# A change to a kernel

A Trainium2 kernel in Tile for eight cores. Each change is traced through the code before it is run; then its result is given, and at the end why.

## The inputs

From the reference program:

~~~python
kernel_name = 'mk_cond_seq_d2_seqx_r8_b96f96'
~~~

The reference program's inputs, by name, type and shape, before any split over the cores:

~~~text
x: bfloat16 [2, 512, 144]
cond_1152: bfloat16 [2, 144]
L0_cond_ln1_w: bfloat16 [144]
L0_cond_ln1_b: bfloat16 [144]
L0_cond_wq: bfloat16 [144, 144]
L0_cond_wk: bfloat16 [144, 144]
L0_cond_wv: bfloat16 [144, 144]
L0_cond_wo: bfloat16 [144, 144]
L0_cond_wo_b: bfloat16 [144]
L0_cond_ln2_w: bfloat16 [144]
L0_cond_ln2_b: bfloat16 [144]
L0_cond_fc1_w: bfloat16 [144, 576]
L0_cond_fc1_b: bfloat16 [576]
L0_cond_fc2_w: bfloat16 [576, 144]
L0_cond_fc2_b: bfloat16 [144]
L0_cond_ada_w: bfloat16 [144, 864]
L0_cond_ada_b: bfloat16 [864]
L1_cond_w_adaln: bfloat16 [144, 864]
L1_cond_b_adaln: bfloat16 [864]
L1_cond_w_qkv: bfloat16 [144, 432]
L1_cond_b_qkv: bfloat16 [432]
L1_cond_w_proj: bfloat16 [144, 144]
L1_cond_b_proj: bfloat16 [144]
L1_cond_w_gate: bfloat16 [144, 4]
L1_cond_w1: bfloat16 [4, 144, 576]
L1_cond_b1: bfloat16 [4, 576]
L1_cond_w2: bfloat16 [4, 576, 144]
L1_cond_b2: bfloat16 [4, 144]
~~~

## The kernel

This version passes the check below.

~~~python
from concourse import mybir, bass
BF = mybir.dt.bfloat16
FP = mybir.dt.float16
F32 = mybir.dt.float32
I32 = mybir.dt.int32
ACT = mybir.ActivationFunctionType
OP = mybir.AluOpType
AX = mybir.AxisListType
ENG = mybir.EngineType
D = 144
H = 16
HD = 9
HID = 576
C2 = 72
NE = 4
LNEXP = "natural_log_exp_and_others"
PAIRS = [(g, hf) for g in range(4) for hf in range(2)]
NSUB = 32
SHIFT = 60.0
RS_LIMIT = 1.0e30
WARM = (7, 0, 2, 1, 1, 1, 2)
def input_shard_spec():
    return {
        "x": ("core_a", None, None),
        "cond_1152": ("core_a", None),
    }
def kernel(tc, ins, outs):
    with (
        tc.tile_pool(name="cst", bufs=1) as cst,
        tc.tile_pool(name="wrk", bufs=2) as wrk,
        tc.tile_pool(name="pbuf", bufs=4) as pbuf,
        tc.tile_pool(name="pss", bufs=2, space=bass.MemoryType.PSUM) as pss,
        tc.tile_pool(name="pst", bufs=2, space=bass.MemoryType.PSUM) as pst,
        tc.tile_pool(name="psq", bufs=1, space=bass.MemoryType.PSUM) as psq,
        tc.tile_pool(name="psa", bufs=1, space=bass.MemoryType.PSUM) as psa,
    ):
        q_v = tc.nc.vector.snap(tc.nc.vector.partition_id() % 4)
        q_p = tc.nc.tensor.snap((tc.nc.tensor.partition_id() % 4) * 128)
        pa_ = tc.nc.scalar.partition_id()
        slots = [tc.nc.scalar.snap((pa_ // 4) * 4 + (pa_ + 1 + i) % 4) for i in range(3)]
        with tc.manual_schedule(engines={ENG.PE, ENG.DVE, ENG.Activation, ENG.Pool, ENG.SP}):
            body(tc, ins, outs, cst, wrk, pbuf, pss, pst, psq, psa, q_v, q_p, slots)
def body(tc, ins, outs, cst, wrk, pbuf, pss, pst, psq, psa, q_v, q_p, slots):
    nc = tc.nc
    out = outs[0]
    V, S, G, PE, SP = nc.vector, nc.scalar, nc.gpsimd, nc.tensor, nc.sync
    def T(shape, dt=FP, name=None):
        return cst.tile(shape, dt, name=name)
    def s_tile():
        return pss.tile([128, 1024], F32, name="s", tag="s")
    def st_tile(dt=F32):
        if dt == F32:
            return pst.tile([128, 512], F32, name="st", tag="st")
        return pst.tile([128, 1024], FP, name="sth", tag="st")
    def pq_tile():
        return psq.tile([128, 512], F32, name="pq", tag="pq")
    def acc_tile():
        return psa.tile([128, 512], F32, name="acc", tag="acc")
    row = lambda ap: ap.rearrange("(o n) -> o n", o=1)
    colv = lambda ap: ap.rearrange("(c p) -> p c", p=C2)
    k72 = lambda ap: ap.rearrange("(c p) n -> p c n", p=C2)
    def kr(c):
        return C2 + 1 if c == 0 else C2
    xall = T([128, 4, D], BF, name="xall")
    cT = T([C2, 2], BF, name="cT")
    ada0 = T([C2 + 1, 2, 6 * D], BF, name="ada0")
    ada1 = T([C2 + 1, 2, 6 * D], BF, name="ada1")
    wq0 = T([C2, 2, D], BF, name="wq0")
    wk0 = T([C2, 2, D], BF, name="wk0")
    wv0 = T([128, 2, D], BF, name="wv0")
    lnp = T([C2, 4, 2], BF, name="lnp")
    wo0 = T([C2 + 1, 2, D], BF, name="wo0")
    f1 = T([128, 2, HID], BF, name="f1")
    f2 = T([128, 5, D], BF, name="f2")
    wqkv = T([128, 2, 3 * D], BF, name="wqkv")
    wo1 = T([C2 + 1, 2, D], BF, name="wo1")
    wg = T([C2, 2, NE], BF, name="wg")
    w1 = T([128, 2, NE, HID], BF, name="w1")
    w2 = T([128, NE, 5, D], BF, name="w2")
    ident = T([128, 128], name="ident")
    G.memset(ident[:], 0.0)
    G.affine_select(
        out=ident[:], in_=ident[:], compare_op=OP.not_equal, fill=1.0, base=0, pattern=[[-1, 128]],
        channel_multiplier=1,
    )
    G.memset(f1[64:128].rearrange("p c n -> p (c n)").bitcast(F32), 0.0)
    G.memset(wqkv[64:128].rearrange("p c n -> p (c n)").bitcast(F32), 0.0)
    V.memset(wv0[64:128].rearrange("p c n -> p (c n)").bitcast(F32), 0.0)
    adw0 = k72(ins["L0_cond_ada_w"][:, :])
    SP.dma_start(out=xall[:], in_=ins["x"][0].rearrange("(p q) d -> p q d", q=4))
    S.dma_start(out=cT[:], in_=colv(ins["cond_1152"][0]))
    SP.dma_start(out=ada0[0:C2, :, 0 : 2 * D], in_=adw0[:, :, 0 : 2 * D])
    S.preload_act_table_set(LNEXP)
    SP.dma_start(out=lnp[:, 0, :], in_=colv(ins["L0_cond_ln1_w"][:]))
    SP.dma_start(out=ada0[C2 : C2 + 1, 0, :], in_=row(ins["L0_cond_ada_b"][:]))
    SP.dma_start(out=lnp[:, 1, :], in_=colv(ins["L0_cond_ln1_b"][:]))
    SP.dma_start(out=wk0[:], in_=k72(ins["L0_cond_wk"][:, :]))
    SP.dma_start(out=wq0[:], in_=k72(ins["L0_cond_wq"][:, :]))
    SP.dma_start(out=wv0[0:C2], in_=k72(ins["L0_cond_wv"][:, :]))
    SP.dma_start(out=ada0[0:C2, :, 2 * D :], in_=adw0[:, :, 2 * D :])
    SP.dma_start(out=lnp[:, 2, :], in_=colv(ins["L0_cond_ln2_w"][:]))
    SP.dma_start(out=lnp[:, 3, :], in_=colv(ins["L0_cond_ln2_b"][:]))
    SP.dma_start(out=wo0[0:C2], in_=k72(ins["L0_cond_wo"][:, :]))
    SP.dma_start(out=wo0[C2 : C2 + 1, 0, :], in_=row(ins["L0_cond_wo_b"][:]))
    SP.dma_start(out=f1[0:C2], in_=k72(ins["L0_cond_fc1_w"][:, :]))
    SP.dma_start(out=f1[C2 : C2 + 1, 0, :], in_=row(ins["L0_cond_fc1_b"][:]))
    SP.dma_start(out=f2[:, 0:4, :], in_=ins["L0_cond_fc2_w"][0:512, :].rearrange("(k p) n -> p k n", p=128))
    SP.dma_start(out=f2[0:64, 4, :], in_=ins["L0_cond_fc2_w"][512:576, :])
    SP.dma_start(out=f2[64:65, 4, :], in_=row(ins["L0_cond_fc2_b"][:]))
    SP.dma_start(out=ada1[0:C2], in_=k72(ins["L1_cond_w_adaln"][:, :]))
    SP.dma_start(out=ada1[C2 : C2 + 1, 0, :], in_=row(ins["L1_cond_b_adaln"][:]))
    SP.dma_start(out=wqkv[0:C2], in_=k72(ins["L1_cond_w_qkv"][:, :]))
    SP.dma_start(out=wqkv[C2 : C2 + 1, 0, :], in_=row(ins["L1_cond_b_qkv"][:]))
    SP.dma_start(out=wo1[0:C2], in_=k72(ins["L1_cond_w_proj"][:, :]))
    SP.dma_start(out=wo1[C2 : C2 + 1, 0, :], in_=row(ins["L1_cond_b_proj"][:]))
    SP.dma_start(out=wg[:], in_=k72(ins["L1_cond_w_gate"][:, :]))
    for e in range(NE):
        SP.dma_start(
            out=w2[:, e, 0:4, :], in_=ins["L1_cond_w2"][e, 0:512, :].rearrange("(k p) n -> p k n", p=128)
        )
    SP.dma_start(out=w2[0:64, :, 4, :], in_=ins["L1_cond_w2"][:, 512:576, :].rearrange("e p n -> p e n"))
    SP.dma_start(out=w2[64:65, :, 4, :], in_=ins["L1_cond_b2"][:, :].rearrange("(o e) n -> o e n", o=1))
    zt = T([128, 512], name="zt")
    V.memset(zt[:].bitcast(F32), 0.0)
    ident_one = T([128, 1], name="ident_one")
    V.memset(ident_one[:], 1.0)
    sc = T([C2 + 1, 2], name="sc")
    V.memset(sc[64 : C2 + 1, :], 1.0)
    hmask = T([128, 4, NSUB], name="hmask")
    G.memset(hmask[:], 1.0 / 3.0)
    G.affine_select(
        out=hmask[:], in_=hmask[:], compare_op=OP.is_ge, fill=0.0, base=0, pattern=[[-32, 4], [0, NSUB]],
        channel_multiplier=1,
    )
    G.affine_select(
        out=hmask[:], in_=hmask[:], compare_op=OP.is_ge, fill=0.0, base=HD - 1, pattern=[[32, 4], [0, NSUB]],
        channel_multiplier=-1,
    )
    bmask = T([128, 4], name="bmask")
    G.memset(bmask[:], 1.0)
    G.affine_select(
        out=bmask[:], in_=bmask[:], compare_op=OP.is_ge, fill=0.0, base=0, pattern=[[-32, 4]], channel_multiplier=1
    )
    G.affine_select(
        out=bmask[:], in_=bmask[:], compare_op=OP.is_ge, fill=0.0, base=31, pattern=[[32, 4]], channel_multiplier=-1
    )
    wkp = [T([128, 2, H, 32], BF, name="wkp%d" % l) for l in range(2)]
    wqp = [T([128, 2, H, 32], BF, name="wqp%d" % l) for l in range(2)]
    sB = T([C2 + 1, 2, 128], name="sB")
    eps = T([128, 2], F32, name="eps")
    V.memset(eps[:, 0:1], 1e-5)
    V.memset(eps[:, 1:2], 1e-6)
    z32 = lambda t: t[:].rearrange("p c h d -> p (c h d)").bitcast(F32)
    V.memset(z32(wkp[0]), 0.0)
    V.memset(wkp[0][64 : C2 + 1, 0, :, HD], 3.0)
    V.memset(wkp[0][64 : C2 + 1, 0, :, HD + 1], -3.0 * SHIFT)
    V.memset(wkp[0][64:C2, 0, :, HD : HD + 2], 0.0)
    G.memset(z32(wqp[0]), 0.0)
    G.memset(wqp[0][64 : C2 + 1, 0, :, HD + 1], 1.0)
    G.memset(wqp[0][64:C2, 0, :, HD + 1], 0.0)
    hT0 = T([128, 2, 512], name="hT0")
    def hpad(eng, t, c1=True):
        f32 = lambda ap: ap.bitcast(F32)
        eng.memset(f32(t[64:128, :, :].rearrange("p c n -> p (c n)")), 0.0)
        if c1:
            eng.memset(t[64 : C2 + 1, 0, :], 1.0)
    hpad(V, hT0)
    Ms = [T([128, 4, 4, 32], name="M%d" % l) for l in range(2)]
    for m_ in Ms:
        G.memset(m_[:].rearrange("p a b c -> p (a b c)").bitcast(F32), 0.0)
    xh = T([128, 4, D], name="xh")
    xown = T([128, 1, D], F32, name="xown")
    sl8 = T([C2, 8, 2], F32, name="sl8")
    V.memset(sl8[:], 0.0)
    V.tensor_copy(sl8[:, 6:7, 0:1], sl8[:, bass.ds(q_v, 1), 1:2])
    for i in range(3):
        S.copy(sl8[:, 7:8, 0:1], sl8[:, bass.ds(slots[i], 1), 1:2])
    mv = T([128, 4, 2], F32, name="mv0")
    rs0 = T([128, 4], F32, name="rs0")
    sts6 = T([128, 4, 6], F32, name="sts6")
    cc_ = T([C2, 2], F32, name="cc_")
    se = T([C2, 2], F32, name="se")
    V.tensor_scalar(out=cc_[:], in0=cT[:], scalar1=-80.0, scalar2=None, op0=OP.max)
    S.activation(se[:], cc_[:], ACT.Exp, scale=-1.0)
    V.bn_stats(sts6[:, 0, :], xall[:, 0, :])
    V.bn_stats(sts6[:, 1, :], xall[:, 1, :])
    V.tensor_scalar(out=se[:], in0=se[:], scalar1=1.0, scalar2=None, op0=OP.add)
    V.bn_stats(sts6[:, 2, :], xall[:, 2, :])
    V.reciprocal(se[:], se[:])
    V.bn_stats(sts6[:, 3, :], xall[:, 3, :])
    V.tensor_tensor(out=sc[0:C2, :], in0=se[:], in1=cT[:], op=OP.mult)
    for j in range(4):
        V.bn_aggr(mv[:, j, :], sts6[:, j, :])
    def rstd(dst, var, n, e):
        t = wrk.tile([128, 4], F32, name="lnv")
        S.activation(t[:, 0:n], var, ACT.Ln, bias=eps[:, e : e + 1])
        S.activation(dst, t[:, 0:n], ACT.Exp, scale=-0.5)
    rstd(rs0[:], mv[:, :, 1], 4, 0)
    def mod_cols(ada, idx, p, o):
        for i in idx:
            for cc in range(2):
                for kc in range(2):
                    k = kr(kc)
                    PE.matmul(
                        p[0:C2, o : o + 1], ada[0:k, kc, i * D + cc * C2 : i * D + (cc + 1) * C2], sc[0:k, kc : kc + 1],
                        start=(kc == 0), stop=(kc == 1),
                    )
                o += 1
    A0 = T([C2, 2, 2], F32, name="A0")
    B0 = T([C2, 2, 2], F32, name="B0")
    def affine0(l, p):
        V.scalar_tensor_tensor(out=A0[:, l, :], in0=p[0:C2, 2:4], scalar=1.0, in1=lnp[:, 2 * l, :], op0=OP.add, op1=OP.mult)
        V.scalar_tensor_tensor(out=B0[:, l, :], in0=p[0:C2, 2:4], scalar=1.0, in1=lnp[:, 2 * l + 1, :], op0=OP.add, op1=OP.mult)
        V.tensor_tensor(out=B0[:, l, :], in0=p[0:C2, 0:2], in1=B0[:, l, :], op=OP.add)
    acc = acc_tile()
    def warm(n, cols=512):
        for _ in range(n):
            PE.matmul(
                acc[:, 512 - cols : 512], zt[:, 0:128], zt[:, 0:cols], start=False, stop=True, skip_group_check=True
            )
    def acc_zero():
        PE.matmul(acc[:, :], zt[:, 0:128], zt[:, :], start=True, stop=True, skip_group_check=True)
    acc_zero()
    PE.matmul(
        acc[:, 384:512], zt[:, 0:128], zt[:, bass.ds(q_p, 128)], start=False, stop=True, skip_group_check=True
    )
    warm(WARM[0])
    pm = s_tile()
    mod_cols(ada0, (0, 1), pm, 0)
    wpad = lambda w: w.rearrange("p c (h d) -> p c h d", d=HD)
    G.tensor_copy(wkp[0][0:C2, :, :, 0:HD], wpad(wk0[:]))
    def norm0(eng, j):
        eng.tensor_scalar(
            out=xh[:, j, :], in0=xall[:, j, :], scalar1=mv[:, j, 0:1], scalar2=rs0[:, j : j + 1],
            op0=OP.subtract, op1=OP.mult,
        )
    pts = [st_tile(FP), st_tile(FP)]
    nmr = T([128, 1], F32, name="nmr")
    V.scalar_tensor_tensor(
        out=nmr[:], in0=mv[:, 3, 0:1], scalar=-1.0, in1=rs0[:, 3:4], op0=OP.mult, op1=OP.mult
    )
    for j in range(3):
        norm0(V, j)
    S.activation(xh[:, 3, :], xall[:, 3, :], ACT.Identity, scale=rs0[:, 3:4], bias=nmr[:])
    G.tensor_copy(wqp[0][0:C2, :, :, 0:HD], wpad(wq0[:]))
    affine0(0, pm)
    warm(2)
    for j in range(4):
        for c in range(2):
            PE.transpose(pts[c][0:C2, j * 128 : (j + 1) * 128], xh[:, j, c * C2 : (c + 1) * C2], ident[:])
    V.tensor_scalar(
        out=hT0[0:C2, 0, :], in0=pts[0][0:C2, 0:512], scalar1=A0[:, 0, 0:1], scalar2=B0[:, 0, 0:1], op0=OP.mult, op1=OP.add
    )
    V.tensor_copy(xown[:], xall[:, bass.ds(q_v, 1), :])
    S.activation(hT0[0:C2, 1, :], pts[1][0:C2, 0:512], ACT.Identity, bias=B0[:, 0, 1:2], scale=A0[:, 0, 1:2])
    vh = T([128, 4, H, 10], name="vh")
    oT = T([C2 + 1, 2, 128], name="oT")
    h2 = T([128, 2, 128], name="h2")
    hm = T([128, 5, 128], name="hm")
    hO1 = T([128, 2, 128], name="hO1")
    lg = T([128, 8], F32, name="lg")
    hme = T([128, NE, 5, 128], name="hme")
    kT = T([128, 4, 512], name="kT")
    qT = T([128, 4, 128], name="qT")
    g_sb = [T([128, 2, D], F32, name="g%d" % l) for l in range(2)]
    wo_f = [T([C2 + 1, 2, D], name="wof%d" % l) for l in range(2)]
    f2_f = T([128, 5, D], name="f2f")
    w2_f = T([128, NE, 5, D], name="w2f")
    G.tensor_copy(sB[0 : C2 + 1, :, :], sc[:, :].unsqueeze(2).to_broadcast([C2 + 1, 2, 128]))
    G.memset(vh[:, :, :, HD], 1.0)
    G.memset(oT[64 : C2 + 1, 0, :], 1.0)
    h4 = T([128, 2, 128], name="h4")
    hT1 = T([128, 2, 3, 128], name="hT1")
    G.memset(w1[64:128, 0].rearrange("p e n -> p (e n)").bitcast(F32), 0.0)
    G.memset(w1[64:128, 1].rearrange("p e n -> p (e n)").bitcast(F32), 0.0)
    for c in range(2):
        SP.dma_start(
            out=w1[0:C2, c, :, :], in_=ins["L1_cond_w1"][:, c * C2 : (c + 1) * C2, :].rearrange("e p h -> p e h")
        )
    SP.dma_start(out=w1[C2 : C2 + 1, 0, :, :], in_=ins["L1_cond_b1"][:, :].rearrange("(o e) h -> o e h", o=1))
    hpad(G, h2)
    hpad(G, hO1)
    hpad(G, h4)
    G.memset(hT1[64:128].rearrange("p c i n -> p (c i n)").bitcast(F32), 0.0)
    G.memset(hm[64:65, 4, :], 1.0)
    G.memset(lg[:], -3.0e38)
    G.memset(hme[64:65, :, 4, :], 1.0)
    def gates(ada, l, p):
        for n, i in enumerate((2, 5)):
            for kc in range(2):
                k = kr(kc)
                PE.matmul(
                    p[:, n * D : (n + 1) * D], sB[0:k, kc, :], ada[0:k, kc, i * D : (i + 1) * D],
                    start=(kc == 0), stop=(kc == 1),
                )
    def fold_wo(wo, l):
        G.tensor_tensor(out=wo_f[l][:, 0, :], in0=wo[:, 0, :], in1=g_sb[l][0 : C2 + 1, 0, :], op=OP.mult)
        G.tensor_tensor(out=wo_f[l][0:C2, 1, :], in0=wo[0:C2, 1, :], in1=g_sb[l][0:C2, 0, :], op=OP.mult)
    def fold_w2(dst, src, l):
        for k in range(5):
            n = 128 if k < 4 else 65
            G.tensor_tensor(out=dst[0:n, k, :], in0=src[0:n, k, :], in1=g_sb[l][0:n, 1, :], op=OP.mult)
    accv = acc[:, 0:160].rearrange("p (h d) -> p h d", d=10)
    r_ = T([128, H], F32, name="r_")
    o_ = T([128, H, HD], name="o_")
    o2 = o_[:].rearrange("p h d -> p (h d)")
    wcol = lambda w, c, g: w[:, c, 4 * g : 4 * g + 4, :].rearrange("p h d -> p (h d)")
    third = 1.0 / 3.0
    def qmm(L, pq, gs, q_rhs):
        for g in gs:
            for c in range(2):
                PE.matmul(
                    pq[:, g * 128 : (g + 1) * 128], wcol(wqp[L], c, g), q_rhs(c, 128),
                    start=(g == 0 and c == 0), stop=(g == 3 and c == 1), skip_group_check=True,
                )
    def kmm(L, dst, g, rhs):
        for c in range(2):
            PE.matmul(dst, wcol(wkp[L], c, g), rhs(c, 128), start=(c == 0), stop=(c == 1))
    kms = [T([128, 4, 4, NSUB], name="km%d" % l) for l in range(2)]
    def kmask(L, src, g, n):
        V.tensor_tensor(
            out=kms[L][:, g : g + n, :, :], in0=src.unsqueeze(2).to_broadcast([128, n, 4, NSUB]),
            in1=hmask[:].unsqueeze(1).to_broadcast([128, n, 4, NSUB]), op=OP.mult,
        )
    def ssub(L, dst, g):
        PE.matmul(
            dst, qT[:, g, :], kms[L][:, g, :, :].rearrange("p h k -> p (h k)"), start=True, stop=True,
        )
    def redsub(M, src, g, n):
        V.tensor_reduce(
            out=M[:, g : g + n, :, HD].rearrange("p a b -> p (a b)"), in_=src[:, 0 : n * 4 * NSUB].rearrange("p (h k) -> p h k", k=NSUB),
            axis=AX.X, op=OP.max, negate=True,
        )
    def mmm(M, pq, g):
        PE.matmul(
            pq[:, g * 128 : (g + 1) * 128], M[:, g, :, :].rearrange("p a b -> p (a b)"), ident[:],
            start=False, stop=True, skip_group_check=True,
        )
    def qdiag(dst, src, g):
        V.tensor_tensor(
            out=dst[:, g, :, :], in0=src.unsqueeze(1).to_broadcast([128, 4, 128]),
            in1=bmask[:].unsqueeze(2).to_broadcast([128, 4, 128]), op=OP.mult,
        )
    def st_mm(unit, qA):
        t = s_tile()
        for b, (g, kb) in enumerate(unit):
            PE.matmul(
                t[:, b * 512 : (b + 1) * 512], kT[:, g, kb * 128 : (kb + 1) * 128],
                qA[:, g, :, :].rearrange("p h q -> p (h q)"), start=True, stop=True,
            )
        return t
    def expu(t, n=2, split=False):
        P = pbuf.tile([128, 1024], BF, name="Pu", tag="Pu")
        if split:
            S.activation(P[:, 0:512], t[:, 0:512], ACT.Exp)
            S.activation(P[:, 512:1024], t[:, 512:1024], ACT.Exp)
        else:
            S.activation(P[:, 0 : n * 512], t[:, 0 : n * 512], ACT.Exp)
        return P
    def pv(unit, P):
        for b, (g, kb) in enumerate(unit):
            for r in range(4):
                h = 4 * g + r
                PE.matmul(
                    accv[:, h, :], P[:, b * 512 + r * 128 : b * 512 + (r + 1) * 128], vh[:, kb, h, :],
                    start=False, stop=True, skip_group_check=True,
                )
    def norm_v(c):
        hs = slice(8 * c, 8 * c + 8)
        V.reciprocal(r_[:, hs], accv[:, hs, HD])
        V.tensor_tensor(
            out=o_[:, hs, :], in0=accv[:, hs, 0:HD], in1=r_[:, hs].unsqueeze(2).to_broadcast([128, 8, HD]), op=OP.mult
        )
    def tr_c(c):
        po = st_tile(FP)
        PE.transpose(po[0:C2, 0:128], o2[:, c * C2 : (c + 1) * C2], ident[:])
        V.tensor_copy(oT[0:C2, c, :], po[0:C2, 0:128])
    def proj(L, pp, c):
        k = kr(c)
        PE.matmul(pp[:, 0:D], oT[0:k, c, :], wo_f[L][0:k, c, :], start=(c == 0), stop=(c == 1))
    x1s = [T([128, D], F32, name="x1_%d" % l) for l in range(2)]
    def resid(L, pp):
        xres = xown[:] if L == 0 else x2[:].unsqueeze(1)
        V.tensor_tensor(out=x1s[L][:].unsqueeze(1), in0=pp[:, 0:D].unsqueeze(1), in1=xres, op=OP.add)
    def tail(L, pp):
        rm = T([128, 1], F32, name="rm%d" % L)
        ub = T([128, 1], name="ub%d" % L)
        fl = T([1, 1], I32, name="fl%d" % L)
        norm_v(1)
        V.tensor_reduce(out=rm[:], in_=accv[:, :, HD], axis=AX.X, op=OP.max)
        po = st_tile(FP)
        PE.transpose(po[0:C2, 0:128], o2[:, C2:D], ident[:])
        V.tensor_scalar(out=ub[:], in0=rm[:], scalar1=RS_LIMIT, scalar2=None, op0=OP.is_gt)
        V.tensor_copy(oT[0:C2, 1, :], po[0:C2, 0:128])
        proj(L, pp, 1)
        pf_ = st_tile()
        PE.matmul(pf_[0:1, 0:1], ub[:], ident_one[:], start=True, stop=True)
        resid(L, pp)
        warm(WARM[2])
        ln_stats(L, lambda: V.tensor_copy(fl[:], pf_[0:1, 0:1]))
        v = nc.values_load(fl[0:1, 0:1], engines=[ENG.PE, ENG.DVE, ENG.Activation], min_val=0, max_val=128)
        ln_rstd(L, L)
        with tc.If(v != 0):
            attention_exact(L)
            ln_stats(L)
            ln_rstd(L, L)
    mvb = [T([128, 2], F32, name="mvb%d" % l) for l in range(3)]
    rsb = [T([128, 1], F32, name="rsb%d" % l) for l in range(3)]
    def ln_stats(L, mid=None):
        st = wrk.tile([128, 6], F32, name="st6")
        V.bn_stats(st[:], (x1s[L] if L < 2 else x2)[:])
        if mid is not None:
            mid()
        V.bn_aggr(mvb[L][:], st[:])
    def ln_rstd(L, e):
        rstd(rsb[L][:], mvb[L][:, 1:2], 1, e)
    def ln_apply(L, dst, A, B, act, wm=0):
        x = x1s[L] if L < 2 else x2
        xb = wrk.tile([128, D], FP, name="xb")
        V.tensor_scalar(out=xb[:], in0=x[:], scalar1=mvb[L][:, 0:1], scalar2=rsb[L][:, 0:1], op0=OP.subtract, op1=OP.mult)
        warm(wm)
        p = [st_tile(FP), st_tile(FP)]
        for c in range(2):
            PE.transpose(p[c][0:C2, 0:128], xb[:, c * C2 : (c + 1) * C2], ident[:])
        for c in range(2):
            if c == 1 and act:
                S.activation(dst[0:C2, 1, :], p[1][0:C2, 0:128], ACT.Identity, bias=B[:, 1:2], scale=A[:, 1:2])
            else:
                V.tensor_scalar(
                    out=dst[0:C2, c, :], in0=p[c][0:C2, 0:128], scalar1=A[:, c : c + 1], scalar2=B[:, c : c + 1],
                    op0=OP.mult, op1=OP.add,
                )
    def attention_exact(L):
        Mx = T([128, 4, 4, 32], name="Mx%d" % L)
        qm = T([128, 4, 4, 128], name="qm%d" % L)
        qx = T([128, 4, 4, 128], name="qx%d" % L)
        V.memset(Mx[:].rearrange("p a b c -> p (a b c)").bitcast(F32), 0.0)
        acc_zero()
        for g in range(4):
            qdiag(qm, qT[:, g, :], g)
            for hf in range(2):
                s = s_tile()
                for i in range(2):
                    PE.matmul(
                        s[:, i * 512 : (i + 1) * 512], qm[0:128, g, 2 * hf + i, :], kT[:, g, :], start=True, stop=True
                    )
                V.tensor_reduce(
                    out=Mx[:, g, 2 * hf : 2 * hf + 2, HD], in_=s[:].rearrange("p (a b) -> p a b", a=2),
                    axis=AX.X, op=OP.max, negate=True,
                )
            pq = st_tile()
            PE.matmul(
                pq[:, 0:128], Mx[:, g, :, :].rearrange("p a b -> p (a b)"), ident[:], start=True, stop=True,
            )
            qdiag(qx, pq[:, 0:128], g)
            V.tensor_tensor(out=qx[:, g, :, :], in0=qx[:, g, :, :], in1=qm[:, g, :, :], op=OP.add)
            for i in range(2):
                unit = ((g, 2 * i), (g, 2 * i + 1))
                pv(unit, expu(st_mm(unit, qx)))
        pp = st_tile()
        for c in range(2):
            norm_v(c)
            tr_c(c)
            proj(L, pp, c)
        resid(L, pp)
    every = T([C2 + 1, 8, 256], name="every")
    groups = [list(range(8))]
    A1 = T([C2, 2, 2], F32, name="A1")
    B1 = T([C2, 2, 2], F32, name="B1")
    x2 = T([128, D], F32, name="x2")
    q0 = lambda c, k: hT0[0:k, c, bass.ds(q_p, 128)]
    q1 = lambda c, k: hO1[0:k, c, :]
    with tc.collective(replica_groups=groups, shared_outs=[every[:]], sems=1) as cc:
        (recv,) = cc.sems
        M = Ms[0]
        h0 = lambda lo, hi: lambda c, k: hT0[0:k, c, lo:hi]
        ka = s_tile()
        kmm(0, ka[:, 0:256], 0, h0(0, 256))
        pq = pq_tile()
        qmm(0, pq, (0,), q0)
        kmm(0, ka[:, 512:768], 0, h0(256, 512))
        kmask(0, ka[:, 0:NSUB].unsqueeze(1), 0, 1)
        S.copy(qT[:, 0, :], pq[:, 0:128])
        V.tensor_scalar(out=kT[:, 0, 0:256], in0=ka[:, 0:256], scalar1=third, scalar2=None, op0=OP.mult)
        ss = st_tile()
        ssub(0, ss[:, 0 : 4 * NSUB], 0)
        redsub(M, ss, 0, 1)
        S.mul(kT[:, 0, 256:512], ka[:, 512:768], third)
        k1 = st_tile()
        kmm(0, k1[:], 1, h0(0, 512))
        mmm(M, pq, 0)
        qA = T([128, 4, 4, 128], name="qA0")
        qdiag(qA, pq[:, 0:128], 0)
        va = s_tile()
        for j in range(4):
            dst = va[:, j * D : (j + 1) * D] if j < 3 else va[:, 512 : 512 + D]
            for c in range(2):
                PE.matmul(dst, hT0[:, c, j * 128 : (j + 1) * 128], wv0[:, c, :], start=(c == 0), stop=(c == 1))
        kmask(0, k1[:, 0:NSUB].unsqueeze(1), 1, 1)
        S.mul(kT[:, 1, :], k1[:], third)
        S.copy(
            vh[:, 0:3, :, 0:HD].rearrange("p a h d -> p (a h) d"), va[:, 0 : 3 * D].rearrange("p (a d) -> p a d", d=HD)
        )
        V.tensor_copy(vh[:, 3, :, 0:HD], va[:, 512 : 512 + D].rearrange("p (a d) -> p a d", d=HD))
        qmm(0, pq, (1, 2, 3), q0)
        warm(WARM[6])
        units = [((g, 2 * i), (g, 2 * i + 1)) for g in range(4) for i in range(2)]
        P = {}
        t = st_mm(units[0], qA)
        S.copy(qT[:, 1:4, :].rearrange("p a b -> p (a b)"), pq[:, 128:512])
        P[0] = expu(t, split=True)
        ss = st_tile()
        ssub(0, ss[:, 0 : 4 * NSUB], 1)
        redsub(M, ss, 1, 1)
        k2 = st_tile()
        kmm(0, k2[:], 2, h0(0, 512))
        mmm(M, pq, 1)
        qdiag(qA, pq[:, 128:256], 1)
        P[1] = expu(st_mm(units[1], qA))
        kmask(0, k2[:, 0:NSUB].unsqueeze(1), 2, 1)
        V.tensor_scalar(out=kT[:, 2, :], in0=k2[:], scalar1=third, scalar2=None, op0=OP.mult)
        P[2] = expu(st_mm(units[2], qA))
        ss = st_tile()
        ssub(0, ss[:, 0 : 4 * NSUB], 2)
        redsub(M, ss, 2, 1)
        gm = st_tile()
        gates(ada0, 0, gm)
        mod_cols(ada0, (3, 4), gm, 2 * D)
        pv(units[0], P[0])
        mmm(M, pq, 2)
        qdiag(qA, pq[:, 256:384], 2)
        V.tensor_copy(g_sb[0][:].rearrange("p a b -> p (a b)"), gm[:, 0 : 2 * D])
        affine0(1, gm[:, 2 * D : 2 * D + 4])
        fold_wo(wo0, 0)
        fold_w2(f2_f, f2, 0)
        P[3] = expu(st_mm(units[3], qA))
        k3 = st_tile()
        kmm(0, k3[:], 3, h0(0, 512))
        kmask(0, k3[:, 0:NSUB].unsqueeze(1), 3, 1)
        V.tensor_scalar(out=kT[:, 3, :], in0=k3[:], scalar1=third, scalar2=None, op0=OP.mult)
        pv(units[1], P[1])
        ss = st_tile()
        ssub(0, ss[:, 0 : 4 * NSUB], 3)
        redsub(M, ss, 3, 1)
        P[4] = expu(st_mm(units[4], qA))
        pv(units[2], P[2])
        mmm(M, pq, 3)
        qdiag(qA, pq[:, 384:512], 3)
        pm3 = pq_tile()
        gates(ada1, 1, pm3)
        mod_cols(ada1, (0, 1, 3, 4), pm3, 2 * D)
        P[5] = expu(st_mm(units[5], qA))
        pv(units[3], P[3])
        norm_v(0)
        P[6] = expu(st_mm(units[6], qA))
        pv(units[4], P[4])
        tr_c(0)
        pp = st_tile()
        P[7] = expu(st_mm(units[7], qA), split=True)
        proj(0, pp, 0)
        S.copy(g_sb[1][:].rearrange("p a b -> p (a b)"), pm3[:, 0 : 2 * D])
        pv(units[5], P[5])
        pv(units[6], P[6])
        pv(units[7], P[7])
        tail(0, pp)
        S.preload_act_table(ACT.Gelu)
        ln_apply(0, h2, A0[:, 1, :], B0[:, 1, :], False, WARM[3])
        for l in range(2):
            o = 2 * D + 4 * l
            V.tensor_scalar(out=A1[:, l, :], in0=pm3[0:C2, o + 2 : o + 4], scalar1=1.0, scalar2=None, op0=OP.add)
            V.tensor_copy(B1[:, l, :], pm3[0:C2, o : o + 2])
        pf1 = s_tile()
        for k in range(5):
            n = 128 if k < 4 else 64
            o = k * 128 if k < 2 else 512 + (k - 2) * 128
            for c in range(2):
                kk = 128
                PE.matmul(
                    pf1[0:n, o : o + 128], f1[0:kk, c, k * 128 : k * 128 + n], h2[0:kk, c, :],
                    start=(c == 0), stop=(c == 1),
                )
        S.activation(hm[:, 0:2, :].rearrange("p a b -> p (a b)"), pf1[:, 0:256], ACT.Gelu)
        S.activation(hm[:, 2:4, :].rearrange("p a b -> p (a b)"), pf1[:, 512:768], ACT.Gelu)
        S.activation(hm[0:64, 4, :], pf1[0:64, 768:896], ACT.Gelu)
        S.preload_act_table_set(LNEXP)
        pf = st_tile()
        for k in range(5):
            kk = 128 if k < 4 else 65
            PE.matmul(pf[:, 0:D], hm[0:kk, k, :], f2_f[0:kk, k, :], start=(k == 0), stop=(k == 4))
        V.tensor_tensor(out=x2[:], in0=pf[:, 0:D], in1=x1s[0][:], op=OP.add)
        ln_stats(2)
        ln_rstd(2, 1)
        ln_apply(2, hO1, A1[:, 0, :], B1[:, 0, :], True, WARM[4])
        for w, off, isk in ((wkp[1], D, True), (wqp[1], 0, False)):
            G.memset(z32(w), 0.0)
            if isk:
                G.memset(w[64 : C2 + 1, 0, :, HD], 3.0)
                G.memset(w[64 : C2 + 1, 0, :, HD + 1], -3.0 * SHIFT)
            else:
                G.memset(w[64 : C2 + 1, 0, :, HD + 1], 1.0)
            src = wqkv[:, :, off : off + D].rearrange("p c (h d) -> p c h d", d=HD)
            G.memset(w[64:C2, 0, :, HD : HD + 2], 0.0)
            G.tensor_copy(w[0 : C2 + 1, 0, :, 0:HD], src[0 : C2 + 1, 0])
            G.tensor_copy(w[0:C2, 1, :, 0:HD], src[0:C2, 1])
        cc.remote_dma_broadcast_einops(
            every[:], hO1[0 : C2 + 1].rearrange("p c n -> p (c n)"), remote_sem=recv, repeat="R p f -> S p R f"
        )
        cc.wait_inc(recv, 16, acquire=[every[:]])
    fin = T([128, 8, D], BF, name="fin")
    with tc.collective(replica_groups=groups, shared_outs=[fin[:]], sems=1) as cc:
        (recv,) = cc.sems
        M = Ms[1]
        wv = wqkv[:, :, 2 * D :]
        acc_zero()
        pq = pq_tile()
        kos = [st_tile(), st_tile()]
        kovs = [k_[:, 0:256].rearrange("p (a b) -> p a b", a=2) for k_ in kos]
        for b in range(2):
            kmm(1, kos[0][:, b * 128 : (b + 1) * 128], b, q1)
        qmm(1, pq, (0, 1), q1)
        S.copy(qT[:, 0:2, :].rearrange("p a b -> p (a b)"), pq[:, 0:256])
        kmask(1, kovs[0][:, :, 0:NSUB], 0, 2)
        S.mul(kT[:, 0:2, 0:128], kovs[0], third)
        for b in range(2):
            kmm(1, kos[1][:, b * 128 : (b + 1) * 128], 2 + b, q1)
        kmask(1, kovs[1][:, :, 0:NSUB], 2, 2)
        S.mul(kT[:, 2:4, 0:128], kovs[1], third)
        ss = st_tile()
        for b in range(2):
            ssub(1, ss[:, b * 4 * NSUB : (b + 1) * 4 * NSUB], b)
        redsub(M, ss, 0, 2)
        qmm(1, pq, (2, 3), q1)
        S.copy(qT[:, 2:4, :].rearrange("p a b -> p (a b)"), pq[:, 256:512])
        va = s_tile()
        vmm = lambda dst, lhs: [
            PE.matmul(dst, lhs(c, 128), wv[:, c, :], start=(c == 0), stop=(c == 1)) for c in range(2)
        ]
        vmm(va[:, 0:D], q1)
        qA = T([128, 4, 4, 128], name="qA1")
        for b in range(2):
            mmm(M, pq, b)
        qdiag(qA, pq[:, 0:128], 0)
        ss = st_tile()
        for b in range(2):
            ssub(1, ss[:, b * 4 * NSUB : (b + 1) * 4 * NSUB], 2 + b)
        redsub(M, ss, 2, 2)
        qdiag(qA, pq[:, 128:256], 1)
        V.tensor_copy(vh[:, 0, :, 0:HD], va[:, 0:D].rearrange("p (a d) -> p a d", d=HD))
        for b in range(2):
            mmm(M, pq, 2 + b)
        for i in range(3):
            S.copy(
                hT1[0 : C2 + 1, :, i, :].unsqueeze(1),
                every[:, bass.ds(slots[i], 1), :].rearrange("p o (c n) -> p o c n", c=2),
            )
        fold_wo(wo1, 1)
        for e in range(NE):
            fold_w2(w2_f[:, e], w2[:, e], 1)
        units = [
            ((0, 0),), ((1, 0), (2, 0)), ((3, 0), (0, 1)), ((0, 2), (0, 3)), ((1, 1), (1, 2)), ((1, 3), (2, 1)),
            ((2, 2), (2, 3)), ((3, 1), (3, 2)), ((3, 3),),
        ]
        oth = lambda c, k: hT1[0:k, c, :, :].rearrange("p i n -> p (i n)")
        P = {}
        def su(u):
            P[u] = expu(st_mm(units[u], qA), len(units[u]))
        def kother(g):
            k_ = st_tile()
            kmm(1, k_[:, 0:384], g, oth)
            V.tensor_scalar(out=kT[:, g, 128:512], in0=k_[:, 0:384], scalar1=third, scalar2=None, op0=OP.mult)
        su(0)
        kother(0)
        qdiag(qA, pq[:, 256:384], 2)
        su(1)
        qdiag(qA, pq[:, 384:512], 3)
        vb = st_tile()
        for i in range(3):
            vmm(vb[:, i * D : (i + 1) * D], lambda c, k: hT1[0:k, c, i, :])
        su(2)
        pv(units[0], P[0])
        kother(1)
        V.tensor_copy(
            vh[:, 1:4, :, 0:HD].rearrange("p a h d -> p (a h) d"), vb[:, 0 : 3 * D].rearrange("p (a d) -> p a d", d=HD)
        )
        su(3)
        pv(units[1], P[1])
        kother(2)
        su(4)
        pv(units[2], P[2])
        kother(3)
        su(5)
        pv(units[3], P[3])
        su(6)
        pv(units[4], P[4])
        su(7)
        pv(units[5], P[5])
        norm_v(0)
        su(8)
        pv(units[6], P[6])
        tr_c(0)
        pp = st_tile()
        proj(1, pp, 0)
        pv(units[7], P[7])
        pv(units[8], P[8])
        tail(1, pp)
        S.preload_act_table(ACT.Gelu_apprx_tanh)
        ln_apply(1, h4, A1[:, 1, :], B1[:, 1, :], False, WARM[5])
        m8 = T([128, 8], F32, name="m8")
        nb = T([128, 1], F32, name="nb")
        tg = T([128, NE], F32, name="tg")
        cw = T([128, NE], F32, name="cw")
        w1f = w1[:].rearrange("p c e h -> p c (e h)")
        tl = st_tile()
        for e in range(NE):
            for c in range(2):
                kk = 128
                PE.matmul(
                    tl[0:64, e * 128 : (e + 1) * 128], w1f[0:kk, c, e * HID + 512 : (e + 1) * HID], h4[0:kk, c, :],
                    start=(c == 0), stop=(c == 1),
                )
        pg = pq_tile()
        for c in range(2):
            PE.matmul(pg[:, 0:NE], h4[0:C2, c, :], wg[:, c, :], start=(c == 0), stop=(c == 1))
        V.tensor_copy(lg[:, 0:NE], pg[:, 0:NE])
        V.max(out=m8[:], in_=lg[:])
        V.tensor_scalar(out=nb[:], in0=m8[:, 0:1], scalar1=m8[:, 1:2], scalar2=-0.5, op0=OP.add, op1=OP.mult)
        S.activation(hme[0:64, :, 4, :], tl[0:64, :].rearrange("p (e n) -> p e n", e=NE), ACT.Gelu_apprx_tanh)
        mains = []
        for e in range(NE):
            if e % 2 == 0:
                mt = s_tile()
            m = mt[:, (e % 2) * 512 : (e % 2 + 1) * 512]
            for k in range(4):
                for c in range(2):
                    kk = 128
                    PE.matmul(
                        m[:, k * 128 : (k + 1) * 128], w1f[0:kk, c, e * HID + k * 128 : e * HID + (k + 1) * 128],
                        h4[0:kk, c, :], start=(c == 0), stop=(c == 1),
                    )
            mains.append(m)
        y = x1s[1]
        for e in range(NE):
            S.activation(hme[:, e, 0:4, :].rearrange("p a b -> p (a b)"), mains[e], ACT.Gelu_apprx_tanh)
            if e == 0:
                S.activation(tg[:], lg[:, 0:NE], ACT.Tanh, bias=nb[:, 0:1])
                V.tensor_scalar(out=tg[:], in0=tg[:], scalar1=0.5, scalar2=0.5, op0=OP.mult, op1=OP.add)
                V.scalar_tensor_tensor(
                    out=cw[:], in0=lg[:, 0:NE], scalar=m8[:, 1:2], in1=tg[:], op0=OP.is_ge, op1=OP.mult
                )
            pb = st_tile()
            for k in range(5):
                kk = 128 if k < 4 else 65
                PE.matmul(pb[:, 0:D], hme[0:kk, e, k, :], w2_f[0:kk, e, k, :], start=(k == 0), stop=(k == 4))
            ny = T([128, D], F32 if e < 3 else BF, name="y_%d" % e)
            V.scalar_tensor_tensor(
                out=ny[:], in0=pb[:, 0:D], scalar=cw[:, e : e + 1], in1=y[:], op0=OP.mult, op1=OP.add
            )
            y = ny
        cc.remote_dma_broadcast_einops(fin[:], y[:], remote_sem=recv, repeat="R p f -> S p R f")
        cc.wait_inc(recv, 16, acquire=[fin[:]])
        for b in range(2):
            (SP if b == 0 else S).dma_start(
                out=out[b].rearrange("(p q) d -> p q d", q=4), in_=fin[:, 4 * b : 4 * b + 4, :]
            )
~~~

## The check

Each version is built for the chip and then run in the instruction-level simulator with its race detector on. The run must end, and the outputs must be finite and agree with the reference within bounds. A version can fail by a data race, a semaphore race, a deadlock, NaN or inf, wrong values, a read of memory that it has not written, or a refusal by the build. The simulator fills memory that was never written with NaN and refuses most reads of bytes that still belong to an earlier tile. Tile gives a tile its slot at its first write; tiles of one tag take their slots in the order in which the code first writes them, while other ready work may be reordered; a deadlock over slots is found when the kernel is built.

## Change 1, to the kernel above

~~~diff
--- before.py
+++ after.py
@@ -17,8 +17,9 @@
 PAIRS = [(g, hf) for g in range(4) for hf in range(2)]
 NSUB = 32
 SHIFT = 60.0
+ONE2 = 0.007826805114746094
 RS_LIMIT = 1.0e30
-WARM = (7, 0, 2, 1, 1, 1, 2)
+WARM = (7, 0, 2, 0, 1, 0, 2, 1)
 def input_shard_spec():
     return {
         "x": ("core_a", None, None),
@@ -85,6 +86,11 @@
     )
     G.memset(f1[64:128].rearrange("p c n -> p (c n)").bitcast(F32), 0.0)
     G.memset(wqkv[64:128].rearrange("p c n -> p (c n)").bitcast(F32), 0.0)
+    zt = T([128, 512], name="zt")
+    V.memset(zt[:].bitcast(F32), 0.0)
+    sl8 = T([C2, 8, 2], F32, name="sl8")
+    V.memset(sl8[:], 0.0)
+    V.tensor_copy(sl8[:, 6:7, 0:1], sl8[:, bass.ds(q_v, 1), 1:2])
     V.memset(wv0[64:128].rearrange("p c n -> p (c n)").bitcast(F32), 0.0)
     adw0 = k72(ins["L0_cond_ada_w"][:, :])
     SP.dma_start(out=xall[:], in_=ins["x"][0].rearrange("(p q) d -> p q d", q=4))
@@ -120,8 +126,6 @@
         )
     SP.dma_start(out=w2[0:64, :, 4, :], in_=ins["L1_cond_w2"][:, 512:576, :].rearrange("e p n -> p e n"))
     SP.dma_start(out=w2[64:65, :, 4, :], in_=ins["L1_cond_b2"][:, :].rearrange("(o e) n -> o e n", o=1))
-    zt = T([128, 512], name="zt")
-    V.memset(zt[:].bitcast(F32), 0.0)
     ident_one = T([128, 1], name="ident_one")
     V.memset(ident_one[:], 1.0)
     sc = T([C2 + 1, 2], name="sc")
@@ -164,15 +168,11 @@
         eng.memset(f32(t[64:128, :, :].rearrange("p c n -> p (c n)")), 0.0)
         if c1:
             eng.memset(t[64 : C2 + 1, 0, :], 1.0)
-    hpad(V, hT0)
     Ms = [T([128, 4, 4, 32], name="M%d" % l) for l in range(2)]
     for m_ in Ms:
         G.memset(m_[:].rearrange("p a b c -> p (a b c)").bitcast(F32), 0.0)
     xh = T([128, 4, D], name="xh")
     xown = T([128, 1, D], F32, name="xown")
-    sl8 = T([C2, 8, 2], F32, name="sl8")
-    V.memset(sl8[:], 0.0)
-    V.tensor_copy(sl8[:, 6:7, 0:1], sl8[:, bass.ds(q_v, 1), 1:2])
     for i in range(3):
         S.copy(sl8[:, 7:8, 0:1], sl8[:, bass.ds(slots[i], 1), 1:2])
     mv = T([128, 4, 2], F32, name="mv0")
@@ -182,6 +182,8 @@
     se = T([C2, 2], F32, name="se")
     V.tensor_scalar(out=cc_[:], in0=cT[:], scalar1=-80.0, scalar2=None, op0=OP.max)
     S.activation(se[:], cc_[:], ACT.Exp, scale=-1.0)
+    for c in range(2):
+        S.copy(hT0[64:128, c, :], zt[64:128, :])
     V.bn_stats(sts6[:, 0, :], xall[:, 0, :])
     V.bn_stats(sts6[:, 1, :], xall[:, 1, :])
     V.tensor_scalar(out=se[:], in0=se[:], scalar1=1.0, scalar2=None, op0=OP.add)
@@ -191,6 +193,7 @@
     V.tensor_tensor(out=sc[0:C2, :], in0=se[:], in1=cT[:], op=OP.mult)
     for j in range(4):
         V.bn_aggr(mv[:, j, :], sts6[:, j, :])
+    V.memset(hT0[64 : C2 + 1, 0, :].bitcast(F32), ONE2)
     def rstd(dst, var, n, e):
         t = wrk.tile([128, 4], F32, name="lnv")
         S.activation(t[:, 0:n], var, ACT.Ln, bias=eps[:, e : e + 1])
@@ -221,10 +224,10 @@
     def acc_zero():
         PE.matmul(acc[:, :], zt[:, 0:128], zt[:, :], start=True, stop=True, skip_group_check=True)
     acc_zero()
+    warm(WARM[0])
     PE.matmul(
         acc[:, 384:512], zt[:, 0:128], zt[:, bass.ds(q_p, 128)], start=False, stop=True, skip_group_check=True
     )
-    warm(WARM[0])
     pm = s_tile()
     mod_cols(ada0, (0, 1), pm, 0)
     wpad = lambda w: w.rearrange("p c (h d) -> p c h d", d=HD)
@@ -251,7 +254,6 @@
     V.tensor_scalar(
         out=hT0[0:C2, 0, :], in0=pts[0][0:C2, 0:512], scalar1=A0[:, 0, 0:1], scalar2=B0[:, 0, 0:1], op0=OP.mult, op1=OP.add
     )
-    V.tensor_copy(xown[:], xall[:, bass.ds(q_v, 1), :])
     S.activation(hT0[0:C2, 1, :], pts[1][0:C2, 0:512], ACT.Identity, bias=B0[:, 0, 1:2], scale=A0[:, 0, 1:2])
     vh = T([128, 4, H, 10], name="vh")
     oT = T([C2 + 1, 2, 128], name="oT")
@@ -475,32 +477,35 @@
         M = Ms[0]
         h0 = lambda lo, hi: lambda c, k: hT0[0:k, c, lo:hi]
         ka = s_tile()
+        kb_ = s_tile()
+        warm(WARM[7])
         kmm(0, ka[:, 0:256], 0, h0(0, 256))
         pq = pq_tile()
         qmm(0, pq, (0,), q0)
-        kmm(0, ka[:, 512:768], 0, h0(256, 512))
+        kmm(0, kb_[:, 0:256], 0, h0(256, 512))
         kmask(0, ka[:, 0:NSUB].unsqueeze(1), 0, 1)
         S.copy(qT[:, 0, :], pq[:, 0:128])
         V.tensor_scalar(out=kT[:, 0, 0:256], in0=ka[:, 0:256], scalar1=third, scalar2=None, op0=OP.mult)
         ss = st_tile()
         ssub(0, ss[:, 0 : 4 * NSUB], 0)
         redsub(M, ss, 0, 1)
-        S.mul(kT[:, 0, 256:512], ka[:, 512:768], third)
+        S.mul(kT[:, 0, 256:512], kb_[:, 0:256], third)
         k1 = st_tile()
         kmm(0, k1[:], 1, h0(0, 512))
-        mmm(M, pq, 0)
-        qA = T([128, 4, 4, 128], name="qA0")
-        qdiag(qA, pq[:, 0:128], 0)
         va = s_tile()
         for j in range(4):
             dst = va[:, j * D : (j + 1) * D] if j < 3 else va[:, 512 : 512 + D]
             for c in range(2):
                 PE.matmul(dst, hT0[:, c, j * 128 : (j + 1) * 128], wv0[:, c, :], start=(c == 0), stop=(c == 1))
+        mmm(M, pq, 0)
+        qA = T([128, 4, 4, 128], name="qA0")
+        qdiag(qA, pq[:, 0:128], 0)
         kmask(0, k1[:, 0:NSUB].unsqueeze(1), 1, 1)
         S.mul(kT[:, 1, :], k1[:], third)
         S.copy(
             vh[:, 0:3, :, 0:HD].rearrange("p a h d -> p (a h) d"), va[:, 0 : 3 * D].rearrange("p (a d) -> p a d", d=HD)
         )
+        V.tensor_copy(xown[:], xall[:, bass.ds(q_v, 1), :])
         V.tensor_copy(vh[:, 3, :, 0:HD], va[:, 512 : 512 + D].rearrange("p (a d) -> p a d", d=HD))
         qmm(0, pq, (1, 2, 3), q0)
         warm(WARM[6])
~~~

### Trace

1. Hunks in the diff's order.
 - Constants: `ONE2` is new. `WARM` grows from 7 to 8 entries; index 3 and index 5 become 0, and index 7 is 1.
 - `zt` and `sl8`, with their memsets and the `q_v` copy, move up ahead of `V.memset(wv0[64:128]...)`. Their old places go.
 - `hpad(V, hT0)` goes. In its place are two `S.copy(hT0[64:128, c, :], zt[64:128, :])` after the Exp into `se`, and `V.memset(hT0[64 : C2 + 1, 0, :].bitcast(F32), ONE2)` after the `bn_aggr` loop.
 - `warm(WARM[0])` now precedes the `q_p` matmul into `acc[:, 384:512]`.
 - The copy into `xown` moves from before the collective to just before the `vh[:, 3]` copy.
 - A second tile of tag "s", `kb_`, takes the second key half that used `ka[:, 512:768]`. `warm(WARM[7])` is added. The `va` matmuls move ahead of `mmm(M, pq, 0)` and its `qdiag`.

2. Is `ONE2` really a pair of fp16 ones? The fp16 one is 0x3C00, so the word must be 0x3C003C00. As fp32, the exponent field is 0x78 = 120, giving 2^-7 = 0.0078125. The mantissa field is 0x003C00 = 15360, giving 1 + 15360/8388608 = 1.0018310546875. The product is 0.00782680511474609375, and the literal rounds to it. Each 4-byte word therefore holds 1.0 and 1.0. The Trainium skill's VectorE page says an immediate is fp32, so no bit is lost.

3. Shape of that memset: `hT0` is [128, 2, 512] fp16, so `hT0[64:73, 0, :]` is [9, 512] with a dense last dimension, and the bitcast gives [9, 256] fp32. The offset within a partition is 0, which is aligned. SBUF is writable by VectorE, and partitions 64 to 72 are the range the old `eng.memset(t[64 : C2 + 1, 0, :], 1.0)` used.

4. Which bytes of `hT0` does the kernel read, and are all written? `q0` and `h0` are called with k = 128, and `va` reads all 128 partitions for c = 0 and 1.
 - Rows 0 to 71 come from the affine writes: `V.tensor_scalar` for c = 0, `S.activation` for c = 1.
 - Rows 64 to 127 get zeros from the two copies, 512 columns each, so both c are covered.
 - Row 72 of c = 0 gets 1.0 from the memset; rows 64 to 71 of c = 0 are ones until the affine write.
 The final contents are row 72 one for c = 0, zero for c = 1, and zero in 73 to 127. That is what `hpad` left.

5. Are those writes ordered? The zero copy for c = 0 is on ScalarE and the ones memset on VectorE, overlapping in partitions 64 to 72. A late zero copy would erase the bias row. The writes go to one tile in the order copy, memset, affine, and Tile records write-after-write between engines and emits the semaphore. The affine writes of 64 to 71 come later in the text and are tracked alike.

6. Does that new dependence close a cycle? ScalarE in order: the `sl8` copies, Exp into `se` (needs `cc_`), the two `hT0` copies (need `zt`), then Ln (needs `mv`). VectorE in order: `zt` memset, `sl8`, ..., `cc_`, `bn_stats`, the add on `se` (needs Exp), reciprocal, the `bn_aggr` loop, the `hT0` memset (needs the c = 0 copy). The copies wait only on `zt`, issued long before. Ln waits on `bn_aggr`, which precedes the memset. No edge runs back.

7. Early block: `zt` is allocated and memset before any reader, the first now being the ScalarE copies and then the PE matmuls. `sl8` is zeroed whole before the copy reads `sl8[:, q_v, 1]`, with q_v from 0 to 3. `for i in range(3)` reads slots 0 to 7 of column 1, never the written column 0. Both names still exist once, so no extra space is taken.

8. PE start: `acc_zero()` has `start=True` over all 512 columns. Seven `warm` matmuls and the `q_p` matmul follow with `start=False`, each adding 0 times 0. The PSUM page says a matmul without the first flag adds where the bit is set, so the order among zero sums does not matter. `q_p` is at most 384, and 384 + 128 = 512 stays inside `zt`. The additional `warm(WARM[7])` also adds zero before any `pv`. `warm(0)` at indices 3 and 5 runs an empty range; index 7 exists in the 8-entry tuple.

9. Slots of tag "s", `bufs=2`, each [128, 1024] fp32 = two banks. The PSUM total is 4 + 2 + 1 + 1 = 8 banks, unchanged. First writes in order: `pm` slot 0, `ka` slot 1, `kb_` slot 0, `va` slot 1, `st_mm(units[0])` slot 0, `st_mm(units[1])` slot 1.
 - `kb_` needs `pm` free: its last reader is `affine0(0, pm)` on VectorE, before the affine write of `hT0`, which the `ka` matmuls need anyway.
 - `va` needs `ka` free: its readers are `kmask(0, ka...)` and the `kT[:, 0, 0:256]` scaling, both on VectorE. The second precedes `redsub` and needs only `ka`.
 - `units[0]` needs `kb_` free: its reader is `S.mul(kT[:, 0, 256:512], kb_[:, 0:256], third)`, needed there for `kT` in any case.
 - `units[1]` needs `va` free: `S.copy` to `vh[:, 0:3]` and `V.tensor_copy` to `vh[:, 3]`.

10. Can the moved `va` block hang PE against VectorE or ScalarE? PE: `ka`, `qmm`, `kb_`, `ssub` (needs `qT` and `kms`), `k1`, `va`, `mmm` (needs `redsub`), `qmm(1,2,3)`, then `units[0]`. VectorE: `kmask` 0, `kT` half, `redsub` (needs `ssub`), `qdiag` (needs `mmm`), `kmask` 1 (needs `k1`), `xown`, `vh[:, 3]`. ScalarE: `qT`, `S.mul` from `kb_`, `S.mul` from `k1`, `vh[:, 0:3]`. Every wait points to work placed earlier in the text, so it terminates. `units[1]` waits on copies fed by `va`, already done on PE. The "st" sequence `pts`, `ss`, `k1`, `ss`, `k2` is unaltered.

11. Bank `pq`: `qmm` for g = 0 alone has `start`, then `mmm(M, pq, 0)` adds to columns 0 to 127, then `qmm` for 1 to 3 finds clear bits and overwrites. The relative order is kept, and `S.copy(qT[:, 0, :], pq[:, 0:128])` still stands before `mmm`.

12. Is `xown` read before its new write? The only readers are `resid(0, pp)`, reached in `tail(0, pp)` and `attention_exact(0)`, both long after. `xall` is never overwritten, and `q_v` is snapped for VectorE, where the copy still sits.

13. No fault was found on any path followed. The riskiest access is the ones row of `hT0`, written over a zero copy from another engine; `V.memset(hT0[64 : C2 + 1, 0, :].bitcast(F32), ONE2)` after the copies in one tracked tile settles it. The next riskiest, `kb_` in the old `pm` slot, is settled by `affine0(0, pm)` having finished with it. The version should pass with the same numbers.

Verdict before the run: it passes the check (chance of passing: 92 in 100).

### Result

The version passed the check.

## Why change 1 passed

A near version produced NaN or inf:

~~~text
concourse.bass_interp.WorkerFailure: Worker process crashed during simulation: 1 (exit code 1), 2 (exit code 1), 3 (exit code 1), 4 (exit code 1), 5 (exit code 1), 6 (exit code 1), 7 (exit code 1), 8 (exit code 1)
Worker 1 raised bass_rust.NonfiniteError: r__327 has 4608 nonfinite elements, 50%
(The other workers' errors are in this exception's `raised`, and on stderr.)
~~~

From that version to this one:

~~~diff
--- before.py
+++ after.py
@@ -18,5 +18,5 @@
 NSUB = 32
 SHIFT = 60.0
-ONE2 = 0.0078278780
+ONE2 = 0.007826805114746094
 RS_LIMIT = 1.0e30
 WARM = (7, 0, 2, 0, 1, 0, 2, 1)
~~~

The change was most likely to break at the ones row of `hT0`, row 72 with c = 0. It is now written through `.bitcast(F32)`, so a single fp32 constant must hold two fp16 ones. `ONE2 = 0.007826805114746094` is 2^-7 × (1 + 15360/2^23), word 0x3C003C00, so both halves are 1.0. The text order copy, memset, affine write on one tracked tile lets Tile keep the ones.

The near version differs only in this literal. `0.0078278780` gives a mantissa of 16512, word 0x3C004080, so even columns hold 2.25 and odd columns 1.0. The row multiplies `-3.0 * SHIFT` for keys and 1.0 for queries. After `third`, an even query's shift is 2.25 × -60 = -135 on odd keys and -303.75 on even keys, instead of -60. Likely every Exp of such a query underflows, its row sum is 0, and `V.reciprocal` gives inf. Odd queries keep -60 on odd keys.

That fits the message: `r__327` has 4608 nonfinite elements, 50%. The broadcast of `r_` in `norm_v` has 128 × 8 × 9 = 9216 elements, and 64 even queries × 72 = 4608. The rule is fp16 packing, from the code; the message shows only nonfinite values, whose count fits its breach.

On a chip. No chip run of this version is shown, and a pass in the simulator leaves that open.

The trace in hindsight. Step 2 decided it: it took the literal apart into 0x3C003C00 instead of trusting the name, and the near version fails at exactly that literal. Steps 3 to 5 cover the shape, coverage and order of the writes that use it. One clause is false: step 9 says `units[0]` needs `S.mul(kT[:, 0, 256:512], ...)` for `kT` in any case, but `units[0]` is `((0, 0), (0, 1))` and reads only `kT[:, 0, 0:256]`; the half that `S.mul` writes is first read by `units[1]`. The slot wait on `kb_` that the step names is real and is met, so the verdict does not change. The pass settles, for the simulator only, the doubts on the order of copy and memset and on a cycle through the `hT0` writes. The trace did not follow what a wrong half-word would do; the underflow path is inferred from the code and the message's count.

To carry over. When a fill of 2-byte elements is rewritten as a 4-byte fill through a bitcast, decode the literal to its bits and check both halves, since a decimal that differs only from the sixth decimal place on can change only every other element.
